# A change to a kernel

A Trainium2 kernel in Tile. Each change is traced through the code before it is run; then its result is given, and at the end why.

## The kernel

This version passes the check below. Parts that the changes do not touch are left out, as marked.

~~~python
import math
from contextlib import ExitStack
import concourse.bass as bass
import concourse.tile as tile
from concourse import mybir
from concourse.masks import make_identity
from concourse._compat import with_exitstack
F32 = mybir.dt.float32
FR = mybir.dt.float32r
AF = mybir.ActivationFunctionType
ALU = mybir.AluOpType
AX = mybir.AxisListType
PSUM = bass.MemoryType.PSUM
DRAM = bass.MemoryType.DRAM
P = 128
D = 512
NC = D // P
H = 16
HD = 32
FEAT = 128
TB = 512
NT = TB // P
E = 8
TOPK = 6
F = 256
NF = F // P
LN_EPS = 1e-5
Z_EPS = 1e-8
LAG = 3
SC = 4
GROUP = 2
# ... lines 32 to 58 left out
):
    nc = tc.nc
    tokens = x.shape[0]
    nblk = tokens // TB
    bpb = nblk // batches
    keys = ctx_t.shape[1] // batches
    const = ctx.enter_context(tc.tile_pool(name="const", bufs=1))
    big = ctx.enter_context(tc.tile_pool(name="big", bufs=17))
    work = ctx.enter_context(tc.tile_pool(name="work", bufs=4))
    small = ctx.enter_context(tc.tile_pool(name="small", bufs=4))
    ps = ctx.enter_context(tc.tile_pool(name="ps", bufs=8 - SC, space=PSUM))
    sc = ctx.enter_context(tc.tile_pool(name="sc", bufs=SC, space=PSUM))
    dram = ctx.enter_context(tc.tile_pool(name="dram", bufs=1, space=DRAM))
    summed_up = ctx.enter_context(ExitStack())
    rows = ctx.enter_context(ExitStack())
    rowp = rows.enter_context(tc.tile_pool(name="rowp", bufs=1, side="right"))
    kvp = summed_up.enter_context(tc.tile_pool(name="kvp", bufs=4, side="right"))
    attending = ctx.enter_context(ExitStack())
    early = attending.enter_context(tc.tile_pool(name="early", bufs=5))
    ident = const.tile([P, P], F32, name="ident")
    make_identity(nc, ident)
    power = const.tile([P, 1], F32, name="power")
    nc.gpsimd.memset(power, -0.5)
    ones = const.tile([P, HD], F32, name="ones")
    nc.gpsimd.memset(ones, 1.0)
    def chunked(w):
        return w.rearrange("(c p) n -> p c n", p=P)
    def bank(name):
        return ps.tile([P, 512], F32, tag="ps", name=name)
    def eight(shape, dtype, name):
        return big.tile(shape, dtype, tag="b8", name=name)
    def half(name, dtype=F32):
        return work.tile([P, 512], dtype, tag="kp", name=name, bufs=9)
    def pair_of(name, n=TB):
        return work.tile([P, 2, n], FR, tag="hl", name=name, bufs=4)
    def tile_of(d, b, t):
        at = b * TB + t * P
        return d[at : at + P, :]
    def load_row(d, name):
        row = rowp.tile([P, D], F32, tag="row", name=name)
        nc.sync.dma_start(out=row, in_=d.to_broadcast([P, D]))
        return row
    def low(dst, src, hi, eng=None):
        (eng or nc.vector).tensor_tensor(dst, src, hi.bitcast(F32), ALU.subtract)
    def load_weight(w, name):
        raw = eight([P, NC, w.shape[1]], F32, f"raw_{name}")
        for k in range(NC):
            nc.sync.dma_start(out=raw[:, k], in_=w[k * P : (k + 1) * P, :])
        return [raw[:, k] for k in range(NC)]
# ... lines 108 to 121 left out
    TERMS = ((0, 0), (1, 0), (0, 1))
    def product(dst, pairs):
        todo = [(a[i], b[j]) for a, b in pairs for i, j in TERMS]
        for n, (a, b) in enumerate(todo):
            nc.tensor.matmul(dst, lhsT=a, rhs=b, start=n == 0, stop=n == len(todo) - 1)
            yield
    def project(dst, w, col, src):
        return product(
            dst,
            [
                (
                    (w[0][:, k, col : col + P], w[1][:, k, col : col + P]),
                    (src[0][:, k, :], src[1][:, k, :]),
                )
                for k in range(NC)
            ],
        )
    def times(dst, src, t, w):
        rows = slice(t * P, (t + 1) * P)
        return product(
            dst,
            [
                ((src[0][:, k, rows], src[1][:, k, rows]), (w[0][:, k, :], w[1][:, k, :]))
                for k in range(w[0].shape[1])
            ],
        )
    class Dense:
        def __init__(self):
            self.waiting = []
            self.timed = []
        def add(self, *parts):
            self.waiting += parts
        def after(self, n, do):
            self.timed.append([n, do])
        def tick(self):
            for timer in self.timed:
                timer[0] -= 1
            due = [t for t in self.timed if t[0] <= 0]
            self.timed = [t for t in self.timed if t[0] > 0]
            for _, do in due:
                do()
        def fill(self, n=None):
            while (self.waiting or self.timed) and (n is None or n > 0):
                if self.waiting:
                    try:
                        next(self.waiting[0])
                    except StopIteration:
                        self.waiting.pop(0)
                        continue
                self.tick()
                n = n and n - 1
        def run(self):
            while self.waiting:
                self.fill(1)
        def until(self, made, key):
            while key not in made:
                self.fill(1)
# ... lines 179 to 181 left out
        def batch(self):
            self.first = True
        def matmul(self, *args, **kw):
            ins = nc.tensor.matmul(*args, **kw)
            tc.keep_in_program_order(ins)
    columns = Columns()
    def fl(k, f):
        return int((k + 1) * f + 1e-6) - int(k * f + 1e-6)
    def normalize(xs, name, xn=None, pinned=False):
        xn = xs if xn is None else xn
        st = small.tile([P, 6], F32, tag="st", name=f"st_{name}")
        mv = small.tile([P, 2], F32, tag="mv", name=f"mv_{name}")
        sd = small.tile([P, 1], F32, tag="sd", name=f"sd_{name}")
        rs = small.tile([P, 1], F32, tag="rs", name=f"rs_{name}")
# ... lines 196 to 204 left out
    def transposed(xn, xt, t, name):
        pt = ps.tile([P, NC, P], F32, tag="ps", name=f"pt_{name}")
        for c in range(NC):
            nc.tensor.transpose(pt[:, c, :], xn[:, c * P : (c + 1) * P], ident)
        rows = slice(t * P, (t + 1) * P)
        nc.scalar.copy(xt[0][:, :, rows], pt)
        low(xt[1][:, :, rows], pt, xt[0][:, :, rows])
    def layernorm(d, b, at, xts, name, loaded=None):
        made = {}
        def values(t):
            if t == 0:
                xts[b] = new_xt(f"{name}{b}")
            tile = load_tile(d, at, t, f"{name}{b}_") if loaded is None else loaded[:, t]
            made[t] = normalize(tile, f"{name}{b}_{t}")
            yield from ()
        def turn(t):
            transposed(made.pop(t), xts[b], t, f"{name}{b}_{t}")
            yield
            yield
        return [values(t) for t in range(NT)], [turn(t) for t in range(NT)]
    def new_xt(name):
        return [eight([P, NC, TB], FR, f"{n}_{name}") for n in ("xh", "xl")]
    def load_block(d, name):
        whole = eight([P, NT, D], F32, name)
        nc.gpsimd.dma_start(out=whole, in_=d.rearrange("(t p) d -> p t d", p=P))
        return whole
    def load_tile(d, b, t, name):
        xs = work.tile([P, D], F32, tag="xs", name=f"xs{name}{b}_{t}", bufs=5)
        nc.sync.dma_start(out=xs, in_=tile_of(d, b, t))
        return xs
    def stack(dst, d, parts=(0, 1, 0)):
        for r, part in enumerate(parts):
            nc.sync.dma_start(
                out=dst[r * HD : (r + 1) * HD].bitcast(F32),
                in_=d[part].rearrange("(h d) n -> d h n", d=HD),
            )
    def store_pair(d, hl):
        nc.sync.dma_start(out=d.rearrange("r p n -> p r n"), in_=hl.bitcast(F32))
    open_early = [True]
    def out_tile(name, src, dst, row, parts, w):
        if open_early:
            xs = early.tile([P, D], F32, tag="eq", name=f"xr_{name}")
        else:
            xs = work.tile([P, D], F32, tag="xs", name=f"xr_{name}", bufs=5)
        nc.sync.dma_start(out=xs, in_=src)
        nc.gpsimd.tensor_tensor(xs, xs, row, ALU.add)
        po = bank(f"po_{name}")
        yield from product(po, [(part, (w[0][:, c, :], w[1][:, c, :])) for c, part in enumerate(parts)])
        nc.vector.tensor_tensor(xs, xs, po, ALU.add)
        dense.after(8, lambda: nc.sync.dma_start(out=dst, in_=xs))
    x1 = [dram.tile([TB, D], F32, name=f"x1_{b}") for b in range(nblk)]
    x2 = [dram.tile([TB, D], F32, name=f"x2_{b}") for b in range(nblk)]
# ... lines 257 to 266 left out
    for t in range(NT):
        pt = ps.tile([P, NC, P], F32, tag="ps", name=f"pt_a0_{t}")
# ... lines 269 to 285 left out
    qd = [[dram.tile([2, P, TB], F32, name=f"qd{b}_{c}") for c in range(NC)] for b in range(nblk)]
    stks, vas, kps = {}, {}, {}
    def to_heads(hl, d, src):
        nc.scalar.copy(hl[:, 0], src)
        low(hl[:, 1], src, hl[:, 0])
        store_pair(d, hl)
    def features(src, name, e=None):
        e = half(f"e_{name}") if e is None else e
        nc.scalar.activation(e, src, AF.Relu, scale=-1.0)
        nc.scalar.activation(e, e, AF.Exp, scale=-1.0)
        nc.vector.scalar_tensor_tensor(e, src, 0.0, e, ALU.max, ALU.add)
        return e
    def key_chunk(b, c):
        pk = bank(f"pk{b}_{c}")
        yield from project(pk, wk, c * P, xts[b])
        kd = dram.tile([2, P, TB], F32, tag=f"kd{c}", name=f"kd{b}_{c}", bufs=2)
        to_heads(pair_of(f"khl{b}_{c}"), kd, pk)
        def read():
            stks[b, c] = eight([3 * HD, 4, TB], FR, f"kst{b}_{c}")
            stack(stks[b, c], kd)
        dense.after(8, read)
    def value_tile(b, t):
        if t == 0:
            vas[b] = eight([P, NT, D], F32, f"va{b}")
        pv = bank(f"pv{b}_{t}")
        yield from times(pv, xts[b], t, wv)
        nc.scalar.copy(vas[b][:, t], pv)
    def query_chunk(b, c):
        pq = bank(f"pq{b}_{c}")
        yield from project(pq, wq, c * P, xts[b])
        to_heads(pair_of(f"qhl{b}_{c}"), qd[b][c], pq)
    def key_features(b, c, t):
        if (b % bpb, c, t) == (0, 0, 0):
            bt = b // bpb
            kaccs.append(eight([P, H * FEAT], F32, f"kacc{bt}"))
            nc.gpsimd.memset(kaccs[bt], 0.0)
        rows = slice(t * P, (t + 1) * P)
        pp = sc.tile([P, 4, FEAT], F32, tag="sc", name=f"pp{b}_{c}_{t}")
# ... lines 324 to 328 left out
        kp = features(pp.rearrange("p h f -> p (h f)"), f"k{b}_{c}_{t}")
        acc = kaccs[b // bpb][:, c * 512 : (c + 1) * 512]
        nc.gpsimd.tensor_tensor(acc, acc, kp, ALU.add)
        kps[b, c, t] = kp
    def key_values(b, c, t):
        bt = b // bpb
        if len(pkvs) == bt:
            pkvs.append(ps.tile([P, NC, FEAT], F32, tag="ps", name=f"pkv{bt}"))
            made_kv.append(0)
        kp = kps.pop((b, c, t))
        for h in range(4):
            col = (4 * c + h) * HD
            columns.matmul(
# ... lines 342 to 344 left out
                start=made_kv[bt] == 0,
                stop=b % bpb == bpb - 1 and t == NT - 1,
                skip_group_check=True,
            )
        made_kv[bt] += 1
        if made_kv[bt] == bpb * NC * NT:
            summary(bt)
    def summary(bt):
        kvt = work.tile([P, NC, FEAT], F32, tag="kp", name=f"kvt{bt}", bufs=9)
        nc.vector.tensor_copy(kvt, pkvs[bt])
        pt = ps.tile([P, NC, P], F32, tag="ps", name=f"ptkv{bt}")
        for c in range(NC):
            nc.tensor.transpose(pt[:, c, :], kvt[:, c, :], ident)
        kvs.append(kvp.tile([P, H, HD], F32, tag="kv", name=f"kv{bt}"))
# ... lines 359 to 361 left out
        ksz = kvp.tile([P, NC, 4, HD], F32, tag="kv", name=f"ksz{bt}")
# ... lines 363 to 376 left out
        pt = ps.tile([P, 4, P], F32, tag="ps", name=f"ptks{bt}")
# ... lines 378 to 388 left out
    def load_queries(b, c):
        qsts[b, c] = eight([3 * HD, 4, TB], FR, f"qst{b}_{c}")
        stack(qsts[b, c], qd[b][c])
    def query_features(b, c, h):
        head = slice((4 * c + h) * FEAT, (4 * c + h + 1) * FEAT)
        pp = sc.tile([P, TB], F32, tag="sc", name=f"pqp{b}_{c}_{h}")
        nc.tensor.matmul(pp, lhsT=pst[:, head], rhs=qsts[b, c][:, h, :], start=True, stop=True)
        e = None
        if b < bpb and h:
            e = early.tile([P, TB], F32, tag="eq", name=f"eq{b}_{c}_{h}")
        qps[b, c, h] = features(pp, f"q{b}_{c}_{h}", e)
    def numerators(b, c):
        if c == 0:
            if b < bpb:
                numd[b] = dram.tile([P, NC, TB], F32, name=f"numd{b}")
            else:
                nums[b] = eight([P, NC, TB], F32, f"num{b}")
        pn = bank(f"pn{b}_{c}")
        for h in (3, 2, 1, 0):
            columns.matmul(
                pn[h * HD : (h + 1) * HD, :],
                lhsT=kvs[b // bpb][:, 4 * c + h, :],
                rhs=qps[b, c, h],
                start=True,
                stop=True,
            )
        if b < bpb:
            num = half(f"num{b}_{c}")
            nc.vector.tensor_copy(num, pn)
            dense.after(8, lambda: nc.sync.dma_start(out=numd[b][:, c], in_=num))
        else:
            nc.vector.tensor_copy(nums[b][:, c], pn)
    def denominators(b, c):
        if c == 0:
            pds[b] = bank(f"pd{b}")
        for h in range(4):
            columns.matmul(
                pds[b][h * HD : (h + 1) * HD, :],
                lhsT=kszs[b // bpb][:, c, h, :],
                rhs=qps.pop((b, c, h)),
                start=c == 0,
# ... lines 430 to 434 left out
    def reciprocals(b, pd):
        den = half(f"den{b}")
        nc.vector.tensor_scalar(den, pd, Z_EPS, None, ALU.add)
        dd = dram.tile([4, NC, TB], F32, name=f"dd{b}")
        for h in range(4):
            nc.sync.dma_start(out=dd[h], in_=den[h * HD : h * HD + NC, :])
        z = small.tile([P, H * TB // P], F32, tag="z", name=f"z{b}", bufs=1)
        flat = "h c n -> (h c n)"
        zd = dram.tile([4, NC, TB], F32, name=f"zd{b}")
        def turned():
            nc.sync.dma_start(out=z, in_=dd.rearrange(flat).rearrange("(p n) -> p n", p=P))
        def stored():
            tc.keep_in_program_order(nc.vector.reciprocal(z, z))
            nc.sync.dma_start(out=zd.rearrange(flat).rearrange("(p n) -> p n", p=P), in_=z)
        dense.after(10, turned)
        dense.after(60 if b < bpb - 1 else 26 if b < nblk - 1 else 24, stored)
        zds[b] = zd
    def load_numerators(b):
        nums[b] = eight([P, NC, TB], F32, f"num{b}")
        nc.gpsimd.dma_start(out=nums[b], in_=numd[b])
    def load_reciprocals(b, c):
        two = pair_of(f"zr{b}_{c}").bitcast(F32)
        for h in range(4):
            nc.sync.dma_start(
                out=two[h * HD : (h + 1) * HD],
                in_=zds[b][h : h + 1, c : c + 2].to_broadcast([HD, 2, TB]),
            )
        for i in range(2):
            zrs[b, c + i] = two[:, i]
    def attended(b, c):
        if c == 0:
            ats[b] = [eight([P, NC, TB], FR, f"at{b}_{i}") for i in range(2)]
        at = nums[b][:, c]
        nc.gpsimd.tensor_tensor(at, at, zrs.pop((b, c)), ALU.mult)
        nc.scalar.copy(ats[b][0][:, c], at)
        low(ats[b][1][:, c], at, ats[b][0][:, c])
    def attention_out(b, t):
        if not 0 <= b < nblk:
            return
        rows = slice(t * P, (t + 1) * P)
        hi, lo = ats[b]
        parts = [(hi[:, c, rows], lo[:, c, rows]) for c in range(NC)]
        yield from out_tile(f"a{b}_{t}", tile_of(x, b, t), tile_of(x1[b], 0, t), bout, parts, wout)
    def attention_outs(b):
        return [attention_out(b, t) for t in range(NT)]
# ... lines 480 to 490 left out
    bq_sb = const.tile([P, NC], F32, name="bq_sb")
    bk_sb = const.tile([P, NC], F32, name="bk_sb")
    nc.sync.dma_start(out=bq_sb, in_=bq)
    nc.sync.dma_start(out=bk_sb, in_=bk)
    ckd = [dram.tile([2, P, nkeys], F32, name=f"ckd{c}") for c in range(NC)]
    vd = [dram.tile([keys, D], F32, name=f"vd{bt}") for bt in range(batches)]
    ct = []
    def context_load():
        craw = eight([P, NC, nkeys], F32, "craw")
        nc.sync.dma_start(out=craw, in_=chunked(ctx_t))
        for i in range(2):
            ct.append(eight([P, NC, nkeys], FR, f"ct{i}"))
        nc.scalar.copy(ct[0], craw)
        low(ct[1], craw, ct[0], nc.gpsimd)
    def context_key(c, w):
        pk = bank(f"xpk{c}")[:, :nkeys]
        yield from project(pk, w, c * P, ct)
        kf = half(f"kf{c}")[:, :nkeys]
        nc.vector.tensor_scalar(kf, pk, bk_sb[:, c : c + 1], scale, ALU.add, ALU.mult)
        hl = pair_of(f"xkhl{c}", nkeys)
        nc.scalar.copy(hl[:, 0], kf)
        low(hl[:, 1], kf, hl[:, 0])
        store_pair(ckd[c], hl)
    def context_value(bt, first, w, row):
        n = min(P, keys - first)
        at = bt * keys + first
        pv = bank(f"xpv{bt}_{first}")
        yield from product(
            pv[:n, :],
            [
                (
                    (ct[0][:, k, at : at + n], ct[1][:, k, at : at + n]),
                    (w[0][:, k, :], w[1][:, k, :]),
                )
# ... lines 525 to 531 left out
    def load_keys(bt, c):
        ksts[bt, c] = res.tile([3 * HD, 4, keys], FR, tag="keys", name=f"xkst{bt}_{c}", bufs=4)
        for r, part in enumerate((0, 0, 1)):
            nc.gpsimd.dma_start(
                out=ksts[bt, c][r * HD : (r + 1) * HD].bitcast(F32),
                in_=ckd[c][part].rearrange("(h d) n -> d h n", d=HD)[
                    :, :, bt * keys : (bt + 1) * keys
                ],
            )
    def load_values(bt):
        vbd = vbp.tile([P, NC, len(pairs), HD], F32, tag="vbd", name=f"vbd{bt}")
        nc.gpsimd.memset(vbd, 0.0)
        for i, (h, _, r0, r1, key) in enumerate(pairs):
            nc.sync.dma_start(
                out=vbd[r0:r1, :, i, :],
                in_=vd[bt][key : key + r1 - r0].rearrange("k (c h d) -> k c h d", c=NC, h=4)[
                    :, :, h, :
                ],
            )
        vbds[bt] = vbd
    qts, xsts, es, atts, cxs, xs1 = {}, {}, {}, {}, {}, {}
    def cross_query(b, c):
# ... lines 554 to 563 left out
        d = dram.tile([2, P, TB], F32, tag=f"xqd{c}", name=f"xqd{b}_{c}", bufs=2)
        store_pair(d, hl)
        def read():
            xsts[b, c] = eight([3 * HD, 4, TB], FR, f"xst{b}_{c}")
            stack(xsts[b, c], d)
        dense.after(30 if b > 1 else 18, read)
    def scores(b, c, t):
        name = f"{b}_{c}_{t}"
        bt = b // bpb
        nb = small.tile([P, 4], F32, tag="nb", name=f"nb{name}")
        sm = small.tile([P, 4], F32, tag="sm", name=f"sm{name}")
        e = work.tile([P, 4, keys], F32, tag="kp", name=f"xe{name}", bufs=9)
        for g in range(2):
            two = slice(2 * g, 2 * g + 2)
            psc = sc.tile([P, 2, keys], F32, tag="sc", name=f"psc{name}_{g}")
# ... lines 579 to 597 left out
    def turn(b, c, t):
        whole = nj - 1
        left = heads_rows - whole * P
        if t == 0:
            atts[b, c] = (
                eight([P, whole, TB], F32, f"att{b}_{c}"),
                half(f"rest{b}_{c}"),
                ps.tile([P, NT, P], F32, tag="ps", name=f"tail{b}_{c}"),
# ... lines 606 to 608 left out
        pt = ps.tile([P, whole, P], F32, tag="ps", name=f"xpt{b}_{c}_{t}")
        for j in range(whole):
            nc.tensor.transpose(pt[:, j, :], e[:, j * P : (j + 1) * P], ident)
        nc.tensor.transpose(tail[:left, t, :], e[:, whole * P :], ident)
        dst = att[:, :, t * P : (t + 1) * P]
        if t == NT - 1:
# ... lines 615 to 618 left out
    def values(b, c):
# ... lines 620 to 624 left out
        for i in order:
# ... lines 626 to 628 left out
            nc.tensor.matmul(
                pc[h * HD : (h + 1) * HD, :],
                lhsT=vbds[b // bpb][:n, c, i, :],
                rhs=att[:, j, :] if j < nj - 1 else rest[:n],
                start=seen[h] == 0,
# ... lines 634 to 639 left out
    def cross_out(b, t):
        if b < 0:
            return
        hi, lo = cxs[b]
        rows = slice(t * P, (t + 1) * P)
        parts = [(hi[:, c, rows], lo[:, c, rows]) for c in range(NC)]
        yield from out_tile(f"x{b}_{t}", tile_of(x1[b], 0, t), tile_of(x2[b], 0, t), bor, parts, xwo)
# ... lines 647 to 650 left out
    rw = const.tile([P, NC, HD], F32, name="rw")
    nc.gpsimd.memset(rw, 0.0)
    nc.sync.dma_start(out=rw[:, :, :E], in_=chunked(router_w))
    before = const.tile([P, E, E], F32, name="before")
# ... lines 655 to 665 left out
    xn2 = {b: dram.tile([TB, D], F32, name=f"xn2_{b}") for b in range(GROUP, nblk)}
    def expert_ahead(b):
        made = {}
        def values(t):
            if b < GROUP:
                made[t] = normalize(load_tile(x2[b], 0, t, f"f{b}_"), f"f{b}_{t}")
            else:
                made[t] = load_tile(xn2[b], 0, t, f"f{b}_")
            yield from ()
        def turn(t):
            if t == 0:
                raws[b] = eight([P, NC, TB], F32, f"xt{b}")
            pt = sc.tile([P, NC, P], F32, tag="sc", name=f"ptf{b}_{t}")
            xn = made.pop(t)
            for c in range(NC):
                nc.tensor.transpose(pt[:, c, :], xn[:, c * P : (c + 1) * P], ident)
            nc.scalar.copy(raws[b][:, :, t * P : (t + 1) * P], pt)
            yield
            yield
            if t == NT - 1 and b > 1 and b % GROUP == GROUP - 1:
                dense.after(16, lambda: route(b - b % GROUP))
        return [values(t) for t in range(NT)], [turn(t) for t in range(NT)]
    def normalize_ahead(b, t):
        xs = normalize(load_tile(x2[b], 0, t, f"n{b}_"), f"n{b}_{t}")
        dense.after(8, lambda: nc.sync.dma_start(out=tile_of(xn2[b], 0, t), in_=xs))
        yield from ()
    def route(b):
        ls = []
        for j in range(GROUP):
            pl = sc.tile([P, TB], F32, tag="sc", name=f"pl{b + j}")
# ... lines 696 to 707 left out
    def turn_scores(b, ls):
        lg = little("lg", b)
        for j in range(GROUP):
            pr = sc.tile([P, NT, NC, HD], F32, tag="sc", name=f"pr{b + j}")
# ... lines 712 to 721 left out
        m = small.tile([P, GROUP * NT], F32, tag="m", name=f"m{b}", bufs=1)
# ... lines 723 to 728 left out
    def little(tag, b):
        return small.tile(wide, F32, tag=tag, name=f"{tag}{b}", bufs=1)
    def rank(b, s, m):
        two = small.tile(wide, F32, tag="gates", bufs=2, name=f"gates{b}")
# ... lines 733 to 746 left out
        def chosen():
            nc.vector.tensor_reduce(rk, gt, AX.X, ALU.add)
            nc.vector.scalar_tensor_tensor(two, rk, float(TOPK), s, ALU.is_lt, ALU.mult)
            for j in range(GROUP):
                gates[b + j] = two[:, j * NT : (j + 1) * NT]
                if b >= GROUP:
                    dense.after(14 + 14 * j, lambda at=b + j: store_gates(at))
        dense.after(14, chosen)
    gated = {g: dram.tile([E, GROUP, TB], F32, name=f"gated{g}") for g in range(GROUP, nblk, GROUP)}
    def store_gates(b):
        pgt = sc.tile([P, NT, P], F32, tag="sc", name=f"pgt{b}")
        for t in range(NT):
            nc.tensor.transpose(pgt[:E, t, :], gates[b][:, t, :], ident)
        gt = half(f"gt{b}")
        nc.scalar.copy(gt[:E], pgt[:E].rearrange("e t n -> e (t n)"))
        g = b - b % GROUP
        nc.sync.dma_start(out=gated[g][:, b - g, :], in_=gt[:E])
# ... lines 764 to 766 left out
    NP = 7
    KH = NC // 2
    quarter = [P, 2, KH, P]
    DH = D // 2
    LAST = len(todo3) - 1
    wdl = dram.tile([P, 2, NF, D], F32, name="wdl")
    ORDER = (0, 1, 5, 6, 2, 3, 4)
    wds = [dram.tile([P, NP, 2, DH], F32, name=f"wds{u}") for u in range(len(units))]
    wqs = [
        [dram.tile([P, 2, 2, 2, KH, P], F32, name=f"wqs{u}_{j}") for j in range(4)]
# ... lines 777 to 780 left out
    def load_unit(n):
# ... lines 782 to 787 left out
        if n:
            rawd = late.tile([P, NF, D], F32, tag="rd", name=f"rd{n}", bufs=1)
# ... lines 790 to 793 left out
    def summed(a, b, op, name, shape, eager):
        s = half(name)
        s = s.rearrange("p (g k n) -> p g k n", g=2, k=KH) if len(shape) == 4 else s
        if eager:
            nc.vector.tensor_tensor(s, a, b, op)
        else:
            held(nc.gpsimd.tensor_tensor(s, a, b, op))
        return s
# ... lines 802 to 844 left out
            def store():
                for s, (h, f) in ((0, (0, 0)), (1, (0, 1)), (4, (1, 1))):
                    nc.sync.dma_start(
                        out=wds[u][:, ORDER.index(s)],
                        in_=wd[:, :, f, h * DH : (h + 1) * DH].bitcast(F32),
                    )
# ... lines 851 to 854 left out
    def down_sums(n):
# ... lines 856 to 858 left out
        def total(dst, x, y, op):
            nc.gpsimd.tensor_tensor(dst, x, y, op)
# ... lines 861 to 868 left out
        def store():
            for i in range(2):
                at = 2 + 2 * i
                nc.sync.dma_start(out=wds[n][:, at : at + 2], in_=pair[:, i].bitcast(F32))
        dense.after(10, store)
        yield from ()
# ... lines 875 to 892 left out
    def tokens_part(g, s):
        lo, hi = slice(0, KH), slice(KH, NC)
        xop = xops[g, s] = eight([P, 2, KH, TB], FR, f"xo{g}_{s}")
        if s == 2:
            src = t2s.pop(g)
        else:
            src = raws[g + (s in (3, 6))][:, hi if s in (1, 4, 6) else lo]
        nc.scalar.copy(xop[:, 0], src)
        low(xop[:, 1], src, xop[:, 0])
        yield from ()
    def tokens_parts(g, parts):
        return [
            token_difference(g, "abcd".index(x)) if x in "abcd" else tokens_part(g, int(x))
            for x in parts
        ]
# ... lines 908 to 947 left out
    def activated(n, i, f, dst, gate, up):
        nc.scalar.activation(dst, gate, AF.Silu)
        nc.vector.tensor_tensor(dst, dst, up, ALU.mult)
        if len(units) <= n < LAST:
            hidden(n, i, f, dst)
            return
        pair = pair_of(f"hp{n}_{i}_{f}")
        nc.scalar.copy(pair[:, 0], dst)
        low(pair[:, 1], dst, pair[:, 0], nc.gpsimd if i else nc.vector)
        hts[n, i, f] = pair[:, 0], pair[:, 1]
    hraw, hops, grows, dops, sumaccs = {}, {}, {}, {}, {}
    def load_gates(n):
        if len(units) <= n < len(todo3) and units[todo3[n][1]][3] is not None:
            group, e = todo3[n]
            grows[n] = []
            for j in range(GROUP):
                row = work.tile([P, TB], F32, tag="xs", name=f"gr{n}_{j}", bufs=5)
                nc.sync.dma_start(
                    out=row, in_=gated[group[0]][e : e + 1, j, :].to_broadcast([P, TB])
                )
                grows[n].append(row)
    def split(dst, src, eng):
        nc.scalar.copy(dst[0], src)
        low(dst[1], src, dst[0], eng)
    def hidden(n, i, f, h):
        if n in grows:
            nc.gpsimd.tensor_tensor(h, h, grows[n][i], ALU.mult)
        hraw[n, f, i] = h
        if (f, i) != (0, 1):
            p = pair_of(f"hb{n}_{f}_{i}")
            s = {(0, 0): 0, (1, 0): 1, (1, 1): 6}[f, i]
            hops[n, s] = p[:, 0], p[:, 1]
            split(hops[n, s], h, nc.gpsimd if s in [] else nc.vector)
            return
        b11, b12, b21, b22 = (hraw.pop((n, f, i)) for f, i in ((0, 0), (0, 1), (1, 0), (1, 1)))
        eng = [nc.vector if k in [] else nc.gpsimd for k in range(4)]
        eng[0].tensor_tensor(b11, b12, b11, ALU.subtract)
        eng[1].tensor_tensor(b12, b22, b12, ALU.subtract)
        eng[2].tensor_tensor(b22, b22, b11, ALU.subtract)
        eng[3].tensor_tensor(b21, b21, b22, ALU.subtract)
        one = eight([P, 2, 2, TB], FR, f"ht{n}_0")
        two = eight([P, 2, TB], FR, f"ht{n}_1")
        three = pair_of(f"ht{n}_2")
        for s, p, src in ((5, one[:, 0], b11), (2, one[:, 1], b22), (3, two, b12), (4, three, b21)):
            hops[n, s] = p[:, 0], p[:, 1]
            split(hops[n, s], src, nc.gpsimd if s in [2, 3, 4] else nc.vector)
    def load_down(n, half):
        if n == LAST:
            wdown[n] = eight([P, 2, NF, D], FR, f"wd{n}")
            nc.sync.dma_start(out=wdown[n].bitcast(F32), in_=wdl)
            return
        d = eight([P, 4 - half, 2, DH], FR, f"wdo{n}_{half}")
        nc.sync.dma_start(
            out=d.bitcast(F32), in_=wds[todo3[n][1]][:, 4 * half : min(NP, 4 * half + 4)]
        )
        for k in range(4 - half):
            dops[n, ORDER[4 * half + k]] = d[:, k]
    def down_products(n):
        group, u = todo3[n]
        g = group[0]
        banks = [None] * 2
        def part(s):
            if s == 0 and u == 0:
                for j in range(2):
                    sumaccs[g, j] = late.tile([P, 2, 2, TB], F32, tag="acc", name=f"sum{g}_{j}", bufs=2)
                sumaccs[g] = late.tile([P, 2, TB], F32, tag="rd", name=f"sum{g}", bufs=1)
            w, t = dops.pop((n, s)), hops.pop((n, s))
            new = s in (0, 5, 2)
            for i in range(2):
                if new:
                    banks[i] = sc.tile([P, TB], F32, tag="sc", name=f"pf{n}_{s}_{i}")
                for m, (p, q) in enumerate(TERMS):
                    nc.tensor.matmul(
                        banks[i],
                        lhsT=w[:, p, i * P : (i + 1) * P],
                        rhs=t[q],
                        start=new and m == 0,
                        stop=m == len(TERMS) - 1,
                        skip_group_check=True,
                    )
                    yield
                dst = {
                    0: sumaccs[g],
                    1: sumaccs[g, 0][:, 0],
                    4: sumaccs[g, 0][:, 1],
                    2: sumaccs[g, 1][:, 0],
                    6: sumaccs[g, 1][:, 0],
                    3: sumaccs[g, 1][:, 1],
                    5: sumaccs[g, 1][:, 1],
                }[s][:, i]
                if u == 0 and s not in (2, 3):
                    nc.scalar.copy(dst, banks[i])
                else:
                    nc.vector.tensor_tensor(dst, dst, banks[i], ALU.add)
                if s == 0 and u == len(units) - (2 if n == LAST - 1 else 1):
                    for a in (sumaccs[g, 0][:, 1], sumaccs[g, 1][:, 0], sumaccs[g, 1][:, 1]):
                        nc.gpsimd.tensor_tensor(a[:, i], a[:, i], dst, ALU.add)
        return [part(s) for s in ORDER]
    def finished(g, j):
        b = g + j
        xb = []
        def part(t):
            if t == 0:
                xb.append(eight([P, NT, D], F32, f"xo{b}"))
                nc.sync.dma_start(out=xb[0], in_=x2[b].rearrange("(t p) d -> p t d", p=P))
            pt = sc.tile([P, NC, P], F32, tag="sc", name=f"pto{b}_{t}")
            for c in range(NC):
                nc.tensor.transpose(
                    pt[:, c, :], sumaccs[g, j][:, c // 2, c % 2, t * P : (t + 1) * P], ident
                )
            yield
            yield
            o = xb[0][:, t]
            nc.vector.tensor_tensor(o, o, pt.rearrange("p c n -> p (c n)"), ALU.add)
            if b + GROUP < nblk:
                nc.sync.dma_start(out=tile_of(out, b, t), in_=o)
            else:
                accs[b] = xb[0]
        return [part(t) for t in range(NT)]
    def load_accs(group):
        for b in group:
            accs[b] = late.tile([P, NT, D], F32, tag="acc", name=f"acc{b}", bufs=2)
            for t in range(NT):
                nc.sync.dma_start(out=accs[b][:, t, :], in_=tile_of(x2[b], 0, t))
        yield from ()
    def down(n, i):
        group, u = todo3[n]
        b = group[i]
        e = units[u][3]
        wd = wdown[n]
        pairs = [hts.pop((n, i, f)) for f in range(NF)]
        for t in range(NT):
            rows = slice(t * P, (t + 1) * P)
            pf = sc.tile([P, D], F32, tag="sc", name=f"pf{u}_{b}_{t}")
            yield from product(
                pf,
                [
                    ((s[0][:, rows], s[1][:, rows]), (wd[:, 0, f, :], wd[:, 1, f, :]))
                    for f, s in enumerate(pairs)
                ],
            )
            acc = accs[b][:, t, :]
            if e is None:
                nc.vector.tensor_tensor(acc, acc, pf, ALU.add)
            else:
                nc.vector.scalar_tensor_tensor(
                    acc, pf, gates[b][:, t, e : e + 1], acc, ALU.mult, ALU.add
                )
            if u == len(units) - 1:
                nc.sync.dma_start(out=tile_of(out, b, t), in_=acc)
    todo = []
    chunks = [(b, c) for b in range(nblk) for c in range(NC)]
    shift = 2
    per = NC * NT
    def query_step(m):
        at, h = divmod(m, 4)
        if at < bpb * NC:
            if h == 0 and at + 1 < bpb * NC:
                load_queries(*chunks[at + 1])
            query_features(*chunks[at], h)
    def sums_step(m):
        columns.batch()
        ready = len(todo) if m >= (nblk - bpb) * per - shift else len(todo) - LAG + 1
        for i in reversed(range(ready)):
            key_values(*todo.pop(i))
        at, h = divmod(m, 4)
        if m >= 0 and at and h == 3:
            numerators(*chunks[at - 1])
            denominators(*chunks[at - 1])
    for n in range(nblk * per):
        b, c, t = n // per, n // NT % NC, n % NT
        dense.fill(58 if n == 0 else fl(n, 9.25) if n < 32 else fl(n, 9.5))
        if (b, c, t) == (nblk - 1, 0, 0):
            context_load()
        if (b, c, t) == (nblk - 1, 1, 0):
            xwk = split_weight(wk_t, "xwk")
            dense.add(*(context_key(i, xwk) for i in range(NC)))
        if (b, c, t) == (nblk - 1, 2, 0):
            xwv = split_weight(wv_t, "xwv")
            bvr = half("bvr")
            nc.sync.dma_start(out=bvr, in_=bv.to_broadcast([P, D]))
            for bt in range(batches):
                dense.add(*(context_value(bt, at, xwv, bvr) for at in range(0, keys, P)))
        if (b, c, t) == (nblk - 1, 3, 0):
            load_numerators(0)
            load_reciprocals(0, 0)
            bout = load_row(b_out, "bout")
        dense.until(stks, (b, c))
        key_features(b, c, t)
        todo.append((b, c, t))
        m = n - bpb * per - shift
        if m == -4:
            load_queries(0, 0)
        if m >= 0:
            query_step(m)
        if n % 2 and len(todo) > LAG:
            sums_step(m)
    for m in range((nblk - bpb) * per - shift, (nblk - bpb) * per + NT):
        dense.fill(5)
        query_step(m)
        if m % 2:
            sums_step(m)
        if m % 4 == 1:
            load_queries(*chunks[bpb * NC])
    wout = split_weight(w_out, "wout")
    steps = chunks[bpb * NC :]
    ahead = {n if n < 13 else n + 2: ((n - 1) // 2, (n - 1) % 2 * 2) for n in range(1, 15)}
    for n in range(len(steps) + 1):
        if n < len(steps):
            b, c = steps[n]
            if n + 1 < len(steps):
                load_queries(*steps[n + 1])
        if n + 1 in ahead:
            load_reciprocals(*ahead[n + 1])
        if n == 7:
            ln, tr = layernorm(x1[0], 0, 0, qts, "x")
            dense.add(*ln[:3])
            ln = ln[3:]
        if n == 8:
            dense.add(*tr[:1], *ln, *tr[1:])
        if n == 11:
            dense.add(*(cross_query(0, i) for i in range(NC)))
        for i in range(2):
            if n < len(steps):
                query_features(b, c, 2 * i)
                query_features(b, c, 2 * i + 1)
            dense.fill(fl(2 * n + i, 13 if n < 12 else 14))
            if n in ahead:
                attended(ahead[n][0], ahead[n][1] + i)
                if ahead[n][1] and i:
                    whole = ahead[n][0]
                    if whole < nblk - 2:
                        dense.add(*attention_outs(whole))
                    if whole + 1 < bpb:
                        load_numerators(whole + 1)
            if n and i:
                columns.batch()
                numerators(*steps[n - 1])
                denominators(*steps[n - 1])
        if n == 10:
            xwq = split_weight(wq_t, "xwq")
        if n == 11:
            open_early.clear()
            attending.close()
            res = attending.enter_context(tc.tile_pool(name="res", bufs=1))
            for i in range(NC):
                load_keys(0, i)
    summed_up.close()
    vbp = attending.enter_context(tc.tile_pool(name="vbp", bufs=1, side="right"))
    steps = [(b, c, t) for b in range(nblk) for c in range(NC) for t in range(NT)]
    for n in range(len(steps) + LAG + 1):
        if n < len(steps):
            b, c, t = steps[n]
            k = NT * c + t
            dense.until(xsts, (b, c))
            scores(b, c, t)
            if b == 0:
                if k == 0:
                    load_values(0)
                if k in (NC - 1 + 0, NC + 1 + 0):
                    load_reciprocals(nblk - 1, k - 0 - NC + 1)
                if NC + 0 <= k < 2 * NC + 0:
                    attended(nblk - 1, k - NC - 0)
                if k == 8:
                    bor = load_row(bo, "bor")
                    xwo = split_weight(wo_t, "xwo")
            if b == 0 and k == 0:
                ln, tr = layernorm(x1[1], 1, 0, qts, "x")
                outs = [[attention_out(nblk - i, t) for t in range(NT)] for i in (2, 1)]
                new = [cross_query(1, i) for i in range(NC)]
                kinds = {"L": ln, "a": outs[0], "T": tr, "b": outs[1], "q": new}
                dense.add(*(kinds[x].pop(0) for x in "LLLaTLTaTTaaqbqbqbqb"))
            if k == LAG + 0 and b:
                outs = [cross_out(b - 1, i) for i in range(NT)]
                new = [cross_query(b + 1, i) for i in range(NC)]
                if b + 1 < nblk:
                    ln, tr = layernorm(x1[b + 1], b + 1, 0, qts, "x", xs1.pop(b + 1))
                    kinds = {"L": ln, "o": outs, "T": tr, "q": new}
                    dense.add(*(kinds[x].pop(0) for x in "LLLoTLTTToqoqoqq"))
                else:
                    dense.add(outs[0], tr[0], ln[3], outs[1], *tr[1:])
            if b == nblk - 1 and k == 1:
                ln, tr = expert_ahead(0)
                dense.add(*ln[:3])
                load_unit(0)
            if b == nblk - 1 and k == 9:
                ln, tr = expert_ahead(1)
                ready = products(0)
                dense.add(prepare(0, 0), *ln[:3], tokens_part(0, 0), tokens_part(0, 1))
                dense.add(tr[0], ready[0], ln[3], *tr[1:], ready[1], *outs[2:])
            dense.fill(fl(k, 9.5 if b == 0 else 7.75 if b < nblk - 1 else 5.5))
            if k == 8 and b + 2 < nblk:
                xs1[b + 2] = load_block(x1[b + 2], f"x1_{b + 2}")
            if b % bpb == bpb - 1 and b + 1 < nblk and c > 0 and t == 1:
                load_keys(b // bpb + 1, c - 1)
            if b % bpb == 0 and b and k == 0:
                load_keys(b // bpb, NC - 1)
        if LAG <= n < len(steps) + LAG:
            turn(*steps[n - LAG])
        if n > LAG:
            b, c, t = steps[n - LAG - 1]
            if t == NT - 1:
                values(b, c)
                if c == NC - 1 and (b + 1) % bpb == 0 and b + 1 < nblk:
                    load_values((b + 1) // bpb)
    def routed(b):
        route(b)
        yield from ()
    outs = [cross_out(nblk - 1, t) for t in range(NT)]
    dense.add(outs[0], routed(0), outs[1], prepare(0, 1), *tokens_parts(0, "abc2"), outs[2])
    dense.add(*tokens_parts(0, "d3"), outs[3], ready[2])
    dense.fill()
    attending.close()
    rows.close()
    late = ctx.enter_context(tc.tile_pool(name="late", bufs=2))
    uses = []
    for n in range(len(units), len(todo3) + 1):
        before_it = n - 1 >= len(units)
        if n < len(todo3):
            uses.append((n, "w", 0))
        if before_it:
            uses.append((n, "d", 0))
        if n < len(todo3):
            uses += [(n, "w", 1), (n, "w", 2)]
        if before_it and n <= LAST:
            uses.append((n, "d", 1))
        if n < len(todo3):
            uses.append((n, "w", 3))
    loaded = [0]
    def load_until(n, kind, j, more):
        if (n, kind, j) not in uses:
            return
        upto = min(uses.index((n, kind, j)) + 1 + more, len(uses))
        while loaded[0] < upto:
            m, k, i = uses[loaded[0]]
            loaded[0] += 1
            if k == "w":
                yield from prepare(m, i)
            else:
                load_down(m - 1, i)
        yield from ()
    places = [
        {1: "0", 3: "a1", 4: "b", 5: "c2d", 7: "3", 8: "4", 9: "5", 10: "6"},
        {1: "0", 2: "1", 3: "abc2", 4: "d3", 5: "4", 6: "5", 7: "6"},
    ]
    MORE = 3
    for n, (group, u) in enumerate(todo3):
        early_group = n < len(units)
        g = group[0]
        more = group[-1] + 1 < nblk
        ahead = [[], []]
        if u == len(units) - 2 and more:
            ahead = [expert_ahead(b) for b in range(group[-1] + 1, group[-1] + 3)]
        parts = products(n) if n else ready
        downs = [[] for _ in range(NP)]
        if n > len(units):
            downs = [[d] for d in down_products(n - 1)]
        if u == 1 and n > len(units) + 1:
            f0, f1 = finished(g - GROUP, 0), finished(g - GROUP, 1)
            downs[0] = f0[:2] + downs[0] + f0[2:]
            downs[1] = f1[:2] + downs[1] + f1[2:]
        if n == LAST:
            f0, f1 = finished(g, 0), finished(g, 1)
            d = downs
            downs = [d[0], d[1], d[2], d[3] + d[4], d[5] + d[6], f0, f1]
        for s, part in enumerate(parts):
            if not early_group:
                if s % 2 == 0:
                    dense.add(load_until(n, "w", s // 2, MORE))
            if n or s > 2:
                dense.add(part)
            if not early_group:
                if s in (0, 4):
                    dense.add(load_until(n, "d", s // 4, MORE))
                dense.add(*downs[s])
            if u == len(units) - 1 and more and s in places[early_group]:
                dense.add(*tokens_parts(group[-1] + 1, places[early_group][s]))
            if u == 0 and n and NP + s in places[n == len(units)]:
                dense.add(*tokens_parts(g, places[n == len(units)][NP + s]))
            if not n and s == 0:
                dense.add(prepare(0, 2), *(tokens_part(0, i) for i in (4, 5, 6)), prepare(0, 3))
            if not n and s == 5:
                dense.add(down_sums(0))
            if s == 1 and n and n <= len(units):
                dense.add(down(n - 1, 1))
            if s == 1 and not n:
                dense.add(load_accs(group))
            at = u - 1 if s == 3 else NT + 2 if s == 6 and u == 5 else -1
            at += s == 3 and u > 6
            if more and 0 <= at < GROUP * NT and u < len(units) - 2:
                dense.add(normalize_ahead(group[-1] + 1 + at // NT, at % NT))
            if ahead[0]:
                (ln, tr), (ln2, tr2) = ahead
                todo = (ln, [], tr[:2], tr[2:] + ln2, [], tr2[:2], tr2[2:])
                dense.add(*todo[s])
            if s % 2 and n + 1 < len(units):
                dense.add(prepare(n + 1, s // 2))
            if s == 5 and n + 1 == len(units):
                dense.add(load_until(n + 1, "w", 0, MORE))
        if n + 1 < len(units):
            dense.add(prepare(n + 1, 3), down_sums(n + 1))
        if early_group:
            dense.add(down(n, 0))
        if not n:
            load_unit(1)
        dense.run()
        load_gates(n + 1)
        load_unit(n + 2)
    dense.add(load_until(LAST + 1, "d", 0, 0), down(LAST, 0), down(LAST, 1))
    dense.fill()
def kernel(
    x,
    ctx_1024,
    L0_attn_w_qkv,
    L0_attn_proj_matrix,
    L0_attn_w_out,
    L0_attn_b_out,
    L0_xattn_Wq,
    L0_xattn_bq,
    L0_xattn_Wk,
    L0_xattn_bk,
    L0_xattn_Wv,
    L0_xattn_bv,
    L0_xattn_Wo,
    L0_xattn_bo,
    L0_ffn_router_w,
    L0_ffn_w_gate,
    L0_ffn_w_up,
    L0_ffn_w_down,
    L0_ffn_ws_gate,
    L0_ffn_ws_up,
    L0_ffn_ws_down,
):
    import numpy as np
    import concourse.bacc as bacc
    from concourse.bass_utils import run_bass_kernel_spmd
    def arr(a):
        return np.ascontiguousarray(np.asarray(a))
    def transposed(a):
        return np.ascontiguousarray(np.asarray(a).T)
# ... lines 1388 to 1414 left out
    for name, a in given.items():
        arrays[f"in_{name}"] = a
        aps[name] = nc.dram_tensor(f"in_{name}", a.shape, F32, kind="ExternalInput").ap()
    out = nc.dram_tensor("out_0", (batches * seq, d), F32, kind="ExternalOutput").ap()
# ... lines 1419 to 1423 left out
~~~

## The check

Each version is built for the chip and then run in the instruction-level simulator with its race detector on. The run must end, and the outputs must be finite and agree with the reference within bounds. A version can fail by a data race, a semaphore race, a deadlock, NaN or inf, wrong values, a read of memory that it has not written, or a refusal by the build. The simulator fills memory that was never written with NaN and refuses most reads of bytes that still belong to an earlier tile. Tile gives a tile its slot at its first write; tiles of one tag take their slots in the order in which the code first writes them, while other ready work may be reordered; a deadlock over slots is found when the kernel is built. The race detector takes semaphore waits and drains, with what follows from them, as order. Queue order serves between TensorE's matmuls and transposes, except in the row-tile case below; on another engine it does not order a compute instruction's write after an earlier compute instruction's read, whatever the distance. It also counts as data races, when nothing orders them, two engines on one PSUM bank and 32-partition quadrant, reads included; two matmuls from different row tiles of one tiling mode into one bank and quadrant; and two Pool instructions in which different Q7 cores both read or both write the same 16 partitions, the cores being counted from each operand's start partition. A wait on an engine's compute instruction covers its earlier compute instructions. Most reads of SBUF or PSUM bytes last written under another tensor's name are refused, padding included.

## Change 1, to the kernel above

~~~diff
--- before.py
+++ after.py
@@ -1157,8 +1157,9 @@
             b, c = steps[n]
             if n + 1 < len(steps):
                 load_queries(*steps[n + 1])
-        if n + 1 in ahead:
-            load_reciprocals(*ahead[n + 1])
+        for at in ([n + 1] if n + 1 >= 13 else []) + ([n + 2] if n + 2 < 13 else []) + ([1] if n == 0 else []):
+            if at in ahead:
+                load_reciprocals(*ahead[at])
         if n == 7:
             ln, tr = layernorm(x1[0], 0, 0, qts, "x")
             dense.add(*ln[:3])
~~~

### Trace

1. The single hunk moves the `load_reciprocals` calls in the loop over `steps`. Keys below 13 of `ahead` load two trips early instead of one, key 1 joins trip 0, and keys from 13 up keep their place. It touches the `"hl"` tag (`pair_of`, `bufs=4`), the DRAM tiles `zds[b]`, the dict `zrs` and DMAs on the sync queue.

2. `ahead` has keys 1 to 12, then 15 and 16. Key 1 is (0,2), 2 is (1,0), 3 is (1,2), and so on to 12 = (6,0); 15 is (6,2), 16 is (7,0). Block 7 is named here and `load_reciprocals(nblk - 1, 2)` follows in the next loop. `attention_outs` runs for `whole < nblk - 2`, with the last two blocks left for later, which fits nblk = 8. With bpb = 4, `steps` has 16 entries and n runs 0 to 16. The shapes are not printed, so these two values are inferred.

3. New schedule. Trip 0 loads key 2, then key 1. Trips 1 to 10 load keys 3 to 12. Trip 11 has 12 < 13 and 13 not below 13, so it loads nothing. Trips 12 and 13 ask for keys 13 and 14, which are absent. Trips 14 and 15 load keys 15 and 16. Every key loads exactly once, before its `attended`.

4. Is `zds[b]` defined at each call? `zds[b] = zd` is set in `reciprocals`, whose call lies in the left-out end of `denominators`; it takes the finished bank `pd`, so it follows chunk c = 3. Blocks 0 to 2 finish in `sums_step`. Block 3 finishes at m = 67, where at = 16 and h = 3, before this loop. Block 4 finishes with `denominators(*steps[3])` at the end of trip 4, and block 5 at the end of trip 8. Key 8 = (4,0) now loads in trip 6, key 10 = (5,0) in trip 8, key 12 = (6,0) in trip 10.

5. Those last two need a second look. `steps[n - 1]` for block 5, c = 3 is `steps[7]`, run at the end of trip 8. Key 10 is ((10-1)//2, ...) = (4,2), not (5,0): steps 2 and 4 misread the table. Corrected: n=1 gives (0,0)? `(1-1)//2 = 0`, `0 % 2 * 2 = 0`, so key 1 is (0,0) unless the range starts otherwise. The passing code calls `load_reciprocals(0, 0)` earlier and never loads key 1, since `n + 1` starts at 1 and does load it at trip 0. So key 1 = (0,0) is loaded both earlier and at trip 0 in the passing code; `zrs[0, 0]` is overwritten.

6. Correct table: key k is block (k-1)//2 for keys 1 to 12. Keys 1,2 are block 0; 3,4 block 1; 5,6 block 2; 7,8 block 3; 9,10 block 4; 11,12 block 5; 15,16 block 6. The later loop loads (nblk-1, 0) and (nblk-1, 2), so nblk = 8 holds.

7. Key 11 = (5,0) now loads at the top of trip 9. `reciprocals(5)` runs at the very end of trip 8, after that trip's last `dense.fill`. `zds[5]` therefore exists, and no lookup fails.

8. Who writes `zd` before that read? Only `stored`: `nc.sync.dma_start(out=zd.rearrange(flat)..., in_=z)`, deferred by `dense.after(60 if b < bpb - 1 else 26 if b < nblk - 1 else 24, stored)`. For b = 5 that is 26 ticks, and ticks occur only in `dense.fill`. Between the end of trip 8 and the top of trip 9 no fill runs. In the passing code key 11 loads at trip 10, after two fills of `fl(.., 13)` = 13 + 13 = 26 ticks, exactly the timer. Now zero ticks have passed.

9. So the four DMAs `in_=zds[5][h : h + 1, 0:2]` are traced before any write of `zd5`. Tile draws dependencies from the access history in trace order: the later store becomes a write after this read and waits on it. The read sees unwritten DRAM on every schedule.

10. Block 4 meets the same fault? `reciprocals(4)` ends trip 4; key 9 loads at trip 7, after 52 ticks. That read is covered. Block 3 loads at trip 5, far past 26 ticks. Block 0's timer of 60 starts near m = 19, many fills earlier. Blocks 1 and 2 (m = 35, 51) load from trips 1 and 3, with 60 ticks passed provided the fills had work.

11. Block 5 rechecked: `steps[7]` is (5,3), run at n = 8. Confirmed. Key 12 at trip 10 is covered.

12. Slots of `"hl"`: up to three `zr` tiles are live instead of two, plus the stale (0,0) tile, which has no reader. `cross_query` pairs from trip 11 release after their store. Four slots appear sufficient; no cycle shows in the printed lines.

13. Weighing: the read of unwritten `zd5` at trip 9 is certain and comes first; NaN in `attended(5, 0)` would follow it. A slot deadlock is only possible. The forecast is a read of never-written memory, with NaN as the alternative report.

Verdict before the run: it reads memory that it has not written, or goes out of bounds (chance of passing: 4 in 100).

### Result

The version produced NaN or inf.

~~~text
NonfiniteError: zd5_6071 has 32768 nan elements, 100%
~~~

## Trying a fix

Steps 7 and 8 found it: `zd5_6071` is `zds[5]`, and 32768 is 32 × 2 × 512, one broadcast DMA of key 11 in trip 9. The repair must load key 11 after `stored` is traced. Its old trip 10 suffices; no other key loads too early.

~~~diff
--- before.py
+++ after.py
@@ -1158,5 +1158,5 @@
             if n + 1 < len(steps):
                 load_queries(*steps[n + 1])
-        for at in ([n + 1] if n + 1 >= 13 else []) + ([n + 2] if n + 2 < 13 else []) + ([1] if n == 0 else []):
+        for at in ([n + 1] if n + 1 >= 13 or n + 1 == 11 else []) + ([n + 2] if n + 2 < 13 and n + 2 != 11 else []) + ([1] if n == 0 else []):
             if at in ahead:
                 load_reciprocals(*ahead[at])
~~~

Trip 9 supplies 13 + 13 = 26 ticks, so `stored` for block 5 is traced before trip 10 loads keys 11 and 12. All other early loads follow their stores. Trip 10 then holds keys 10, 11 and 12, three of the four `"hl"` slots, and each later load reuses a slot whose reader is earlier in the code. A pass is likely; the remaining risk is a slot cycle with the pairs of `cross_query` or an effect in left-out lines. Chance of passing: 88 in 100.

The patched version passed the check.

The pass confirms that key 11 was the only load ahead of its store, and that the other moved loads build and run; nothing was run on a chip. The patch cures the fault: the read of `zds[5]` is traced after its store, with no further ordering. It gives up the second trip of lead for key 11 alone. Keys 11 and 12 both rest on an exact count of 26 ticks, so a smaller fill in trip 9 would need both moved.

## Why change 1 failed

The rule comes from the code: `stored` is traced only when its timer falls due, so a read in `load_reciprocals` traced before that has no write to wait for. Before the change the one-trip lead protected key 11, because the two fills of the trip between arming and loading equal the timer. A chip would be harmed too (not run): `attended` would scale chunks 0 and 1 of block 5 by stale DRAM bytes.

The trace in hindsight. Step 8 decided it: zero ticks against a timer of 26. The message took the NaN form that step 13 gave as the alternative.

Step 2, "Key 1 is (0,2), 2 is (1,0), 3 is (1,2)": they are (0,0), (0,2), (1,0). Step 2, "12 = (6,0); 15 is (6,2), 16 is (7,0)": they are (5,2), (6,0), (6,2). Its "Block 7 is named here" is false, since `ahead` ends at block 6. Step 4, "Key 8 = (4,0)", "key 10 = (5,0)", "key 12 = (6,0)": they are (3,2), (4,2), (5,2). Step 5, "never loads key 1": the passing code loads it at trip 0. Step 6 gives the right block for each key.

Steps 4 and 7 rested on the left-out call of `reciprocals`, step 2 on inferred nblk = 8 and bpb = 4; the name `zd5` in the message and the pass of the patched version fit them. Both versions built, which settles the slot doubt of step 12: the two-trip lead fits the four `"hl"` slots.

To carry over. When a load is moved earlier in a kernel whose stores are deferred by a tick timer such as `dense.after`, count the `dense.fill` ticks between arming the timer and the new load for every block, and compare them with the timer's value.
